# A change to a kernel

A Trainium2 kernel in Tile for eight cores. Each change is traced through the code before it is run; then its result is given, and at the end why.

## The inputs

From the reference program:

~~~python
kernel_name = 'mk_conv_preact_d2_conv_nhwc384_e50372'
~~~

The reference program's inputs, by name, type and shape, before any split over the cores:

~~~text
x: bfloat16 [16, 56, 56, 384]
L0_conv_w_h: bfloat16 [384, 384]
L0_conv_b_h: bfloat16 [384]
L0_conv_w_c: bfloat16 [384, 384]
L0_conv_b_c: bfloat16 [384]
L0_conv_w_r1: bfloat16 [384, 96]
L0_conv_b_r1: bfloat16 [96]
L0_conv_w_r2: bfloat16 [96, 1152]
L0_conv_b_r2: bfloat16 [1152]
L0_conv_w_p: bfloat16 [384, 384]
L0_conv_b_p: bfloat16 [384]
~~~

## The kernel

This version passes the check below.

~~~python
import numpy as np
import ml_dtypes
from concourse import bass, mybir
from concourse.libnrt import PhysicalAddress, logical_to_physical_core_id
from concourse.replica_groups import get_dma_mask_from_physical
BF = mybir.dt.bfloat16
F32 = mybir.dt.float32
ALU = mybir.AluOpType
ACTF = mybir.ActivationFunctionType
AX = mybir.AxisListType
G = [list(range(8))]
C = 384
HW = 3136
P = 112
NT = 28
T = 4
NG = NT // T
W0S = (0, 119, 247)
W1S = (138, 266, 384)
SLOTS = (
    [(0, 16 * k, 1, k) for k in range(3)]
    + [(0, 48 + 16 * k, 7, k) for k in range(3)]
    + [(0, 96 + 16 * k, 3, k) for k in range(2)]
    + [(1, 0, 3, 2)]
    + [(1, 16 + 16 * k, 5, k) for k in range(3)]
    + [(1, 64 + 16 * k, 0, k) for k in range(2)]
    + [(1, 96 + 16 * k, 4, k) for k in range(2)]
    + [(2, 0, 0, 2), (2, 32, 4, 2)]
)
SHIFT = (-2, -1, 0, 1, 2, 1, 0, -1)
EDGES = (
    (0, 0, 96, -1),
    (0, 96, 128, 1),
    (1, 0, 64, 1),
    (1, 64, 96, -2),
    (1, 96, 128, 2),
    (2, 0, 32, -2),
    (2, 32, 64, 2),
)
def input_shard_spec():
    return {"x": (("core_a", "core_b", "hbm"), None, None, None)}
def _bf(a):
    return np.ascontiguousarray(a).astype(ml_dtypes.bfloat16)
def _consts():
    b5 = np.zeros((P, 113), np.float32)
    for o in range(P):
        lo, hi = max(o % 56 - 2, 0), min(o % 56 + 2, 55)
        for i in range(lo, hi + 1):
            b5[o - o % 56 + i, o] = 60 // (hi - lo + 1)
    b5[:, 112] = 1.0
    ind = np.zeros((P, 3), np.float32)
    ind[:, 0] = 1.0
    ind[:56, 1] = 1.0
    ind[56:, 2] = 1.0
    ch = np.arange(C)
    gm = (ch[:, None] // 12 == ch[None, :] // 12).astype(np.float32)
    d = ch[:, None] - ch[None, :]
    c20 = ((d >= -10) & (d <= 9)).astype(np.float32)
    c20p = np.zeros((128, 3, 147), np.float32)
    for k in range(3):
        c20p[:, k, : W1S[k] - W0S[k]] = c20[128 * k : 128 * k + 128, W0S[k] : W1S[k]]
    perm = np.zeros((C, C), np.float32)
    for s, p0, res, k in SLOTS:
        for i in range(16):
            perm[8 * (16 * k + i) + res, 128 * s + p0 + i] = 1.0
    em = np.zeros((C, 5), np.float32)
    for c in range(C):
        s = SHIFT[c % 8]
        em[c, 4] = abs(s) / 56.0
        rows = {1: (3,), 2: (2, 3), -1: (0,), -2: (0, 1), 0: ()}[s]
        for r in rows:
            em[c, r] = 1.0 / HW
    def nat(a):
        return a.reshape(3, 128, -1).transpose(1, 0, 2)
    bfs = dict(b5=b5, ind=ind, gm=nat(gm), c20=c20p, perm=nat(perm), ident=np.eye(128, dtype=np.float32))
    return {k: _bf(v) for k, v in bfs.items()}, nat(em).astype(np.float32)
def low_bits(mask, n, rot=0):
    e = [i for i in range(16) if mask >> i & 1]
    e = [e[(rot + k) % len(e)] for k in range(n)]
    return sum(1 << i for i in e)
def kernel(tc, ins, outs):
    nc = tc.nc
    x, out = ins["x"], outs[0]
    V, A, PE = nc.vector, nc.scalar, nc.tensor
    pid = nc.sync.partition_id()
    S = 3
    E = 2
    NE = 8
    xd = x.rearrange("i h w c -> i (h w) c").rearrange("i (n p) c -> i p n c", p=P)
    ov = out.rearrange("i h w c -> (i h w) c").rearrange("(r i n p) c -> r i p n c", r=8, i=2, p=P)
    oa = out.rearrange("i h w c -> (i h w) c").rearrange("(r i n p) c -> i p r n c", r=8, i=2, p=P)
    cbf, emf = _consts()
    from contextlib import ExitStack
    with ExitStack() as es:
        cp = es.enter_context(tc.sbuf_pool(name="const", bufs=1))
        xp = es.enter_context(tc.sbuf_pool(name="xin", bufs=2))
        tp = es.enter_context(tc.sbuf_pool(name="xT", bufs=1))
        sp = es.enter_context(tc.sbuf_pool(name="S", bufs=1))
        yp = es.enter_context(tc.sbuf_pool(name="y", bufs=1))
        wp_ = es.enter_context(tc.sbuf_pool(name="work", bufs=2))
        sm = es.enter_context(tc.sbuf_pool(name="small", bufs=2))
        s1 = es.enter_context(tc.sbuf_pool(name="small1", bufs=1))
        rp = es.enter_context(tc.sbuf_pool(name="recv", bufs=1))
        pt = es.enter_context(tc.psum_pool(name="pt", bufs=2))
        pg = es.enter_context(tc.psum_pool(name="pg", bufs=1))
        pp = es.enter_context(tc.psum_pool(name="pp", bufs=2))
        pb = es.enter_context(tc.psum_pool(name="pb", bufs=1))
        pn = es.enter_context(tc.psum_pool(name="pn", bufs=1))
        xtiles = {}
        def load(i, g, eng):
            t = xp.tile([P, T, C], BF, name="xin")
            eng.dma_start(out=t[:], in_=xd[i][:, g * T : (g + 1) * T, :])
            xtiles[i, g] = t
        cst = {}
        for n in ("ident", "ind", "gm", "perm", "b5", "c20"):
            a = cbf[n]
            t = cp.tile(list(a.shape), BF, name=f"c_{n}")
            h = nc.inline_tensor(a, name=f"cd_{n}")
            nc.scalar.dma_start(out=t[:], in_=h[:])
            cst[n] = t
        em = cp.tile([128, 3, 5], F32, name="em")
        nc.scalar.dma_start(out=em[:], in_=nc.inline_tensor(emf, name="cd_em")[:])
        ident = cst["ident"]
        wt = {}
        for n, key in (("wh", "L0_conv_w_h"), ("wc", "L0_conv_w_c"), ("wp", "L0_conv_w_p")):
            t = cp.tile([128, 3, C], BF, name=n)
            nc.gpsimd.dma_start(out=t[:], in_=ins[key].rearrange("(k p) j -> p k j", p=128))
            wt[n] = t
        wr1 = cp.tile([128, 3, 96], BF, name="wr1")
        nc.gpsimd.dma_start(out=wr1[:], in_=ins["L0_conv_w_r1"].rearrange("(k p) j -> p k j", p=128))
        wr2 = cp.tile([96, 3 * C], BF, name="wr2")
        nc.gpsimd.dma_start(out=wr2[:], in_=ins["L0_conv_w_r2"][:, :])
        bias = {}
        for n, key in (("bh", "L0_conv_b_h"), ("bc", "L0_conv_b_c")):
            t = cp.tile([128, 3], BF, name=n)
            nc.gpsimd.dma_start(out=t[:], in_=ins[key].rearrange("(k p) -> p k", p=128))
            bias[n] = t
        br1 = cp.tile([96, 1], BF, name="br1")
        nc.gpsimd.dma_start(out=br1[:], in_=ins["L0_conv_b_r1"].rearrange("(p o) -> p o", o=1))
        br2 = cp.tile([128, 3, 3], BF, name="br2")
        nc.gpsimd.dma_start(out=br2[:], in_=ins["L0_conv_b_r2"].rearrange("(m p k) -> p m k", p=128, k=3))
        bp = cp.tile([1, C], BF, name="bp")
        nc.gpsimd.dma_start(out=bp[:], in_=ins["L0_conv_b_p"].rearrange("(o c) -> o c", o=1))
        br1f = cp.tile([96, 1], F32, name="br1f")
        V.tensor_copy(br1f[:], br1[:])
        ones = cp.tile([1, 128], BF, name="ones")
        V.memset(ones[:], 1.0)
        pbias = cp.tile([128, 3], F32, name="pbias")
        V.scalar_tensor_tensor(pbias[:], bias["bh"][:], 2.0, bias["bc"][:], op0=ALU.mult, op1=ALU.add)
        wcT = cp.tile([128, 3, C], BF, name="wcT")
        whT0 = cp.tile([128, 3, C], BF, name="whT0")
        whTs = cp.tile([128, 3, C], BF, name="whTs")
        V.memset(whT0[:], 0.0)
        V.memset(whTs[:], 0.0)
        def weight_prep():
            for kj in range(3):
                ps = pt.tile([128, C], BF, name="pt")
                for kc in range(3):
                    PE.transpose(ps[:, kc * 128 : kc * 128 + 128], wt["wc"][:, kc, kj * 128 : kj * 128 + 128], ident[:])
                A.copy(wcT[:, kj, :], ps[:])
                ps = pt.tile([128, C], BF, name="pt")
                for kc in range(3):
                    PE.transpose(ps[:, kc * 128 : kc * 128 + 128], wt["wh"][:, kc, kj * 128 : kj * 128 + 128], ident[:])
                pv = ps[:].rearrange("p (i e) -> p e i", e=8)
                w0 = whT0[:, kj, :].rearrange("p (i e) -> p e i", e=8)
                for e in (2, 6):
                    V.tensor_copy(w0[:, e, :], pv[:, e, :])
                for s, p0, res, k in SLOTS:
                    V.tensor_copy(whTs[:, kj, 128 * s + p0 : 128 * s + p0 + 16], pv[:, res, 16 * k : 16 * k + 16])
        def split(src, shape, name, n=2):
            hl = sm.tile(shape + [2], BF, name=name)
            lo = sm.tile(shape, F32, name=name + "l")
            idx = (slice(None),) * len(shape)
            V.tensor_copy(hl[idx + (0,)], src)
            V.tensor_tensor(lo[:], src, hl[idx + (0,)], op=ALU.subtract)
            V.tensor_copy(hl[idx + (1,)], lo[:])
            return hl
        Sx = [sp.tile([128, HW], BF, name=f"S{s}") for s in range(3)]
        V.memset(Sx[2][:], 0.0)
        V.memset(Sx[2][64:65, :], 1.0)
        V.memset(Sx[2][96:97, :], 1.0)
        xT = [tp.tile([128, 3, HW], BF, name="xT")] * 2
        y = [yp.tile([P, NT, C], BF, name=f"y{i}") for i in range(2)]
        q2 = [yp.tile([128, 3, NG, T * 113], BF, name="q")] * 2
        st = {}
        def stage_a(i):
            gram = pg.tile([128, 3, 133], F32, name="gram")
            for g in range(NG):
                load(i, g, nc.sync)
                xt = xtiles[i, g]
                for kt in range(3):
                    ps = pt.tile([128, T * P], BF, name="pt")
                    for t in range(T):
                        n = g * T + t
                        xb = xt[:, t, kt * 128 : kt * 128 + 128]
                        PE.transpose(ps[:, t * P : (t + 1) * P], xb, ident[:P, :P])
                        first = n == 0 and kt == 0
                        last = n == NT - 1
                        PE.matmul(gram[:, kt, 0:128], xb, xb, start=first, stop=last, skip_group_check=True)
                        PE.matmul(gram[:, kt, 128:129], xb, cst["ind"][:, 0:1], start=False, stop=last, skip_group_check=True)
                        if n == 0:
                            PE.matmul(gram[:, kt, 129:131], xb, cst["ind"][:, 1:3], start=False, stop=True, skip_group_check=True)
                        if last:
                            PE.matmul(gram[:, kt, 131:133], xb, cst["ind"][:, 1:3], start=False, stop=True, skip_group_check=True)
                    dst = xT[i][:, kt, g * T * P : (g + 1) * T * P]
                    if (g * 3 + kt) % 2:
                        V.tensor_copy(dst, ps[:])
                    else:
                        A.copy(dst, ps[:])
            for n, (s, p0, res, k) in enumerate(SLOTS):
                sh = SHIFT[res] * 56
                src = xT[i][res : 128 : 8, k, :]
                dst = Sx[s][p0 : p0 + 16, :]
                eng = nc.sync if n % 2 else nc.gpsimd
                if sh > 0:
                    eng.dma_start(out=dst[:, sh:], in_=src[:, : HW - sh])
                else:
                    eng.dma_start(out=dst[:, : HW + sh], in_=src[:, -sh:])
            cs = sm.tile([128, 3, 2], F32, name="cs")
            junk = s1.tile([128, 128], F32, name="junk")
            for kt in range(3):
                V.scalar_tensor_tensor(junk[:], gram[:, kt, 0:128], 1.0 / HW, ident[:], op0=ALU.mult, op1=ALU.mult, accum_out=cs[:, kt, 1:2])
            V.tensor_scalar(cs[:, :, 0:1], gram[:, :, 128:129], 1.0 / HW, None, op0=ALU.mult)
            ee = sm.tile([128, 3, 4], F32, name="ee")
            V.tensor_tensor(ee[:], gram[:, :, 129:133], em[:, :, 0:4], op=ALU.mult)
            es_ = sm.tile([128, 3], F32, name="es")
            V.tensor_reduce(es_[:], ee[:], axis=AX.X, op=ALU.add)
            csl = split(cs[:], [128, 3, 2], "csl")
            ps = pt.tile([128, 3, 4], F32, name="pt")
            for m in range(3):
                for k in range(3):
                    if abs(k - m) <= 1:
                        PE.matmul(ps[:, m, :], cst["gm"][:, k, m * 128 : m * 128 + 128], csl[:, k].rearrange("p a b -> p (a b)"),
                                  start=(m == 0 and k == 0), stop=True, skip_group_check=True)
            gs = sm.tile([128, 3, 2], F32, name="gs")
            V.tensor_reduce(gs[:], ps[:].rearrange("p m (a b) -> p m a b", a=2), axis=AX.X, op=ALU.add)
            V.tensor_scalar(gs[:], gs[:], 1.0 / 12, None, op0=ALU.mult)
            mrd = sm.tile([128, 3, 3], F32, name="mrd")
            V.tensor_copy(mrd[:, :, 0], gs[:, :, 0])
            var = sm.tile([128, 3], F32, name="var")
            V.tensor_tensor(var[:], gs[:, :, 0], gs[:, :, 0], op=ALU.mult)
            V.tensor_tensor(var[:], gs[:, :, 1], var[:], op=ALU.subtract)
            V.tensor_scalar(var[:], var[:], 0.0, 1e-5, op0=ALU.max, op1=ALU.add)
            A.activation(var[:], var[:], ACTF.Sqrt)
            V.reciprocal(mrd[:, :, 1], var[:])
            d = sm.tile([128, 3], F32, name="d")
            V.tensor_tensor(d[:], cs[:, :, 0], gs[:, :, 0], op=ALU.subtract)
            e2 = sm.tile([128, 3], F32, name="e2")
            V.tensor_tensor(e2[:], gs[:, :, 0], em[:, :, 4], op=ALU.mult)
            V.tensor_tensor(e2[:], es_[:], e2[:], op=ALU.subtract)
            V.tensor_tensor(mrd[:, :, 2], d[:], e2[:], op=ALU.subtract)
            u = sm.tile([128, 3, 2], BF, name="u")
            V.tensor_tensor(u[:, :, 0], mrd[:, :, 2], mrd[:, :, 1], op=ALU.mult)
            V.tensor_tensor(u[:, :, 1], d[:], mrd[:, :, 1], op=ALU.mult)
            pl = pt.tile([128, 3, 2], F32, name="pt")
            for m in range(3):
                for w, col in (("wh", 0), ("wc", 1)):
                    for k in range(3):
                        PE.matmul(pl[:, m, col : col + 1], wt[w][:, k, m * 128 : m * 128 + 128], u[:, k, col : col + 1],
                                  start=(m == 0 and k == 0 and col == 0), stop=(k == 2), skip_group_check=True)
            pls = sm.tile([128, 3, 2], F32, name="pls")
            V.tensor_copy(pls[:], pl[:])
            pool = sm.tile([128, 3], F32, name="pool")
            V.scalar_tensor_tensor(pool[:], pls[:, :, 0], 2.0, pls[:, :, 1], op0=ALU.mult, op1=ALU.add)
            poolb = sm.tile([128, 3], BF, name="poolb")
            V.tensor_tensor(poolb[:], pool[:], pbias[:], op=ALU.add)
            ps1 = pt.tile([96, 1], F32, name="pt")
            for k in range(3):
                PE.matmul(ps1[:], wr1[:, k, :], poolb[:, k : k + 1], start=(k == 0), stop=(k == 2))
            h1 = sm.tile([96, 1], BF, name="h1")
            A.activation(h1[:], ps1[:], ACTF.Gelu, bias=br1f[:])
            ps2 = pt.tile([128, 3, 3], F32, name="pt")
            w2v = wr2[:].rearrange("p (m c k) -> p m k c", m=3, k=3)
            for m in range(3):
                for k in range(3):
                    PE.matmul(ps2[:, m, k : k + 1], w2v[:, m, k, :], h1[:], start=(m == 0 and k == 0), stop=True, skip_group_check=True)
            lg = sm.tile([128, 3, 3], F32, name="lg")
            V.tensor_tensor(lg[:], ps2[:], br2[:], op=ALU.add)
            mx = sm.tile([128, 3], F32, name="mx")
            V.tensor_reduce(mx[:], lg[:], axis=AX.X, op=ALU.max)
            V.tensor_tensor(lg[:], lg[:], mx[:].unsqueeze(2).to_broadcast([128, 3, 3]), op=ALU.subtract)
            A.activation(lg[:], lg[:], ACTF.Exp)
            V.tensor_reduce(mx[:], lg[:], axis=AX.X, op=ALU.add)
            V.reciprocal(mx[:], mx[:])
            a2 = sm.tile([128, 3], F32, name="a2")
            V.tensor_tensor(a2[:], lg[:, :, 2], mx[:], op=ALU.mult)
            a01 = sm.tile([128, 3], F32, name="a01")
            V.tensor_tensor(a01[:], lg[:, :, 0], lg[:, :, 1], op=ALU.add)
            V.tensor_tensor(a01[:], a01[:], mx[:], op=ALU.mult)
            wa01 = s1.tile([128, 3, C], BF, name="wa01")
            wa2 = s1.tile([128, 3, C], BF, name="wa2")
            for k in range(3):
                V.tensor_scalar(wa01[:, k], wt["wp"][:, k], a01[:, k : k + 1], None, op0=ALU.mult)
                A.mul(wa2[:, k], wt["wp"][:, k], a2[:, k : k + 1])
            mrl = split(mrd[:, :, 0:2], [128, 3, 2], "mrl")
            ps3 = pt.tile([128, 3, 4], F32, name="pt")
            for m in range(3):
                for k in range(3):
                    PE.matmul(ps3[:, m, :], cst["perm"][:, k, m * 128 : m * 128 + 128], mrl[:, k].rearrange("p a b -> p (a b)"),
                              start=(m == 0 and k == 0), stop=(k == 2), skip_group_check=True)
            ms = sm.tile([128, 3, 2], F32, name="ms")
            V.tensor_reduce(ms[:], ps3[:].rearrange("p m (a b) -> p m a b", a=2), axis=AX.X, op=ALU.add)
            for s, p0, p1, sh in EDGES:
                n = abs(sh) * 56
                dst = Sx[s][p0:p1, 0:n] if sh > 0 else Sx[s][p0:p1, HW - n :]
                V.tensor_copy(dst, ms[p0:p1, s, 0:1].to_broadcast([p1 - p0, n]))
            Wx = sm.tile([128, 3, C], BF, name="Wx")
            Ws = sm.tile([128, 3, C], BF, name="Ws")
            for m in range(3):
                pw = pp.tile([128, C], F32, name="P")
                for k in range(3):
                    PE.matmul(pw[:], wcT[:, k, m * 128 : m * 128 + 128], wa2[:, k], start=(k == 0), stop=False)
                for k in range(3):
                    PE.matmul(pw[:], whT0[:, k, m * 128 : m * 128 + 128], wa01[:, k], start=False, stop=(k == 2))
                A.mul(Wx[:, m], pw[:], mrd[:, m, 1:2])
                V.tensor_tensor(Wx[:, m, m * 128 : m * 128 + 128], Wx[:, m, m * 128 : m * 128 + 128], ident[:], op=ALU.add)
                pw = pp.tile([128, C], F32, name="P")
                for k in range(3):
                    PE.matmul(pw[:], whTs[:, k, m * 128 : m * 128 + 128], wa01[:, k], start=(k == 0), stop=(k == 2))
                V.tensor_scalar(Ws[:, m], pw[:], ms[:, m, 1:2], None, op0=ALU.mult)
            nm = sm.tile([128, 3, 2], F32, name="nm")
            V.tensor_scalar(nm[:, :, 0], mrd[:, :, 0], -1.0, None, op0=ALU.mult)
            V.tensor_scalar(nm[:, :, 1], ms[:, :, 0], -1.0, None, op0=ALU.mult)
            nml = split(nm[:], [128, 3, 2], "nml")
            bv = sm.tile([128, 3, 2], F32, name="bv")
            t1 = sm.tile([128, 3], F32, name="t1")
            V.tensor_tensor(bv[:, :, 0], bias["bh"][:], a01[:], op=ALU.mult)
            V.tensor_tensor(t1[:], bias["bc"][:], a2[:], op=ALU.mult)
            V.tensor_tensor(bv[:, :, 0], bv[:, :, 0], t1[:], op=ALU.add)
            V.tensor_tensor(bv[:, :, 1], pls[:, :, 0], a01[:], op=ALU.mult)
            V.tensor_tensor(t1[:], pls[:, :, 1], a2[:], op=ALU.mult)
            V.tensor_tensor(bv[:, :, 1], bv[:, :, 1], t1[:], op=ALU.add)
            V.tensor_tensor(bv[:, :, 1], bv[:, :, 1], bv[:, :, 0], op=ALU.add)
            bvl = split(bv[:], [128, 3, 2], "bvl")
            pv_ = pt.tile([1, C], F32, name="pt")
            n = 0
            for k in range(3):
                for b in range(2):
                    PE.matmul(pv_[:], bvl[:, k, 1, b : b + 1], wt["wp"][:, k], start=(n == 0), stop=(n == 5))
                    n += 1
            vrow = s1.tile([1, C], F32, name="vrow")
            V.tensor_tensor(vrow[:], pv_[:], bp[:], op=ALU.add)
            gv = sm.tile([1, 32], F32, name="gv")
            V.tensor_reduce(gv[:], vrow[:].rearrange("p (g e) -> p g e", e=12), axis=AX.X, op=ALU.add)
            gvr = s1.tile([1, 32, 12], F32, name="gvr")
            V.tensor_scalar(gvr[:], gv[:].unsqueeze(2).to_broadcast([1, 32, 12]), 1.0 / 12, None, op0=ALU.mult)
            gvf = gvr[:].rearrange("p g e -> p (g e)")
            pr = pt.tile([1, C], F32, name="pt")
            n = 0
            for k in range(3):
                for b in range(2):
                    PE.matmul(pr[:], bvl[:, k, 0, b : b + 1], wt["wp"][:, k], start=(n == 0), stop=False)
                    PE.matmul(pr[:], nml[:, k, 0, b : b + 1], Wx[:, k], start=False, stop=False)
                    PE.matmul(pr[:], nml[:, k, 1, b : b + 1], Ws[:, k], start=False, stop=(n == 5))
                    n += 1
            brow = s1.tile([1, C], F32, name="brow")
            V.tensor_tensor(brow[:], pr[:], bp[:], op=ALU.add)
            V.tensor_tensor(brow[:], brow[:], gvf, op=ALU.subtract)
            bhi = s1.tile([1, C], BF, name="bhi")
            V.tensor_copy(bhi[:], brow[:])
            V.tensor_tensor(brow[:], brow[:], bhi[:], op=ALU.subtract)
            V.tensor_copy(Ws[64:65, 2, :], bhi[:])
            V.tensor_copy(Ws[96:97, 2, :], brow[:])
            gvh = s1.tile([1, 2, C], BF, name="gvh")
            V.tensor_copy(gvh[:, 0], gvf)
            V.tensor_tensor(gvr[:].rearrange("p g e -> p (g e)"), gvf, gvh[:, 0], op=ALU.subtract)
            V.tensor_copy(gvh[:, 1], gvf)
            mb_ = s1.tile([128, 3, 2, P], BF, name="mb_")
            for k in range(3):
                V.tensor_copy(mb_[:, k], nml[:, k, 0, :].unsqueeze(2).to_broadcast([128, 2, P]))
            pm = pt.tile([P, C], F32, name="pt")
            for b in range(2):
                PE.matmul(pm[:], ones[:, 0:P], gvh[:, b], start=(b == 0), stop=False, skip_group_check=True)
            pc = pp.tile([128, 3], F32, name="P")
            for m in range(3):
                for b in range(2):
                    PE.matmul(pc[:, m : m + 1], gvh[:, b, m * 128 : m * 128 + 128], ones[:, 0:1], start=(m == 0 and b == 0), stop=True, skip_group_check=True)
            pm2 = pp.tile([P, C], F32, name="P")
            for m in range(3):
                for b in range(2):
                    PE.matmul(pm2[:, m * 128 : m * 128 + 128], mb_[:, m, b], ident[:], start=(m == 0 and b == 0), stop=True, skip_group_check=True)
            m2b = sm.tile([P, C], F32, name="m2b")
            V.tensor_copy(m2b[:], pm[:])
            V.tensor_tensor(m2b[:], m2b[:], pm2[:], op=ALU.subtract)
            nm2 = sm.tile([128, 3], F32, name="nm2")
            V.tensor_tensor(nm2[:], nm[:, :, 0], pc[:], op=ALU.subtract)
            st[i] = dict(Wx=Wx, Ws=Ws, m2b=m2b, nm2=nm2)
        def stage_b(i, g):
            d = st[i]
            sq = wp_.tile([P, T, C], BF, name="sq")
            for t in range(T):
                n = g * T + t
                tok = slice(n * P, (n + 1) * P)
                ps = pp.tile([P, C], F32, name="P")
                for k in range(3):
                    PE.matmul(ps[:], xT[i][:, k, tok], d["Wx"][:, k], start=(k == 0), stop=False)
                PE.matmul(ps[:], Sx[0][:, tok], d["Ws"][:, 0], start=False, stop=False)
                PE.matmul(ps[:], Sx[1][:, tok], d["Ws"][:, 1], start=False, stop=False)
                PE.matmul(ps[:], Sx[2][0:97, tok], d["Ws"][0:97, 2], start=False, stop=True)
                A.activation(sq[:, t], ps[:], ACTF.Square)
                V.tensor_tensor(y[i][:, n], ps[:], d["m2b"][:], op=ALU.add)
            for k in range(3):
                pq = pb.tile([128, T, 113], F32, name="b5")
                for t in range(T):
                    PE.matmul(pq[:, t], sq[:, t, k * 128 : k * 128 + 128], cst["b5"][:], start=(t == 0), stop=True, skip_group_check=True)
                dst = q2[i][:, k, g, :]
                if k == 1:
                    V.tensor_scalar(dst, pq[:].rearrange("p t n -> p (t n)"), 1.0 / 60, None, op0=ALU.mult)
                else:
                    A.mul(dst, pq[:].rearrange("p t n -> p (t n)"), 1.0 / 60)
        def stage_v(i):
            d = st[i]
            ss = sm.tile([128, 3, 1], F32, name="ss")
            qv = q2[i][:].rearrange("p k g (t n) -> p k (g t) n", n=113)
            for k in range(3):
                V.tensor_reduce(ss[:, k], qv[:, k, :, 112], axis=AX.X, op=ALU.add)
            ssl = split(ss[:, :, 0], [128, 3], "ssl")
            ps = pt.tile([128, 3, 2], F32, name="pt")
            for m in range(3):
                for k in range(3):
                    if abs(k - m) <= 1:
                        PE.matmul(ps[:, m, :], cst["gm"][:, k, m * 128 : m * 128 + 128], ssl[:, k],
                                  start=(m == 0 and k == 0), stop=True, skip_group_check=True)
            v2 = sm.tile([128, 3], F32, name="v2")
            V.tensor_reduce(v2[:], ps[:], axis=AX.X, op=ALU.add)
            V.tensor_scalar(v2[:], v2[:], 60.0 / (12 * HW), 1e-5, op0=ALU.mult, op1=ALU.add)
            V.reciprocal(v2[:], v2[:])
            c2 = sm.tile([128, 3, 147], BF, name="c2")
            for k in range(3):
                V.tensor_scalar(c2[:, k], cst["c20"][:, k], v2[:, k : k + 1], None, op0=ALU.mult)
            d["c2"] = c2
        def stage_c(i, g):
            d = st[i]
            s2 = wp_.tile([128, 3, T * P], BF, name="s2")
            for k in range(3):
                pq = pb.tile([128, T, P], F32, name="b5")
                for t in range(T):
                    PE.matmul(pq[:, t], y[i][:, g * T + t, k * 128 : k * 128 + 128], cst["b5"][:, 0:P], start=(t == 0), stop=True, skip_group_check=True)
                A.activation(s2[:, k], pq[:].rearrange("p t n -> p (t n)"), ACTF.Square, bias=d["nm2"][:, k : k + 1], scale=1.0 / 60)
            rt_ = wp_.tile([P, T, C], BF, name="ratio")
            for t in range(T):
                nd = []
                for w in range(2):
                    ps = pn.tile([P, C], F32, name=f"nd{w}")
                    for k in range(3):
                        if w == 0:
                            lhs = s2[:, k, t * P : (t + 1) * P]
                        else:
                            lhs = q2[i][:, k, g, t * 113 : t * 113 + P]
                        PE.matmul(ps[:, W0S[k] : W1S[k]], lhs, d["c2"][:, k, 0 : W1S[k] - W0S[k]], start=(k == 0), stop=(k == 2), skip_group_check=True)
                    nd.append(ps)
                den = s1.tile([P, C], F32, name="den")
                V.reciprocal(den[:], nd[1][:])
                V.scalar_tensor_tensor(rt_[:, t], nd[0][:], 1e-36, den[:], op0=ALU.max, op1=ALU.mult)
            V.tensor_scalar(rt_[:], rt_[:], 1.0, None, op0=ALU.min)
            yt = y[i][:, g * T : (g + 1) * T]
            nc.gpsimd.tensor_tensor(yt, rt_[:], yt, op=ALU.add)
        rts = [rp.tile([P, 7, E * C], BF, name=f"rt{j}") for j in range(S)]
        def exchange(cc, k):
            data, cred = cc.sems[:S], cc.sems[S:]
            j = k % S
            i, g = divmod(k, NT // E)
            rt = rts[j]
            mine = y[i][:, g * E : (g + 1) * E, :]
            for arm in tc.SwitchCoreId([mybir.EngineType.Pool], n=128):
                r = arm.logical % 8
                base = arm.logical - r
                PA = [PhysicalAddress.from_phys(logical_to_physical_core_id(base + q, arm.node_id_4, trn_type="TRN2")) for q in range(8)]
                if r:
                    if k >= S:
                        cc.wait_inc(cred[j], 1, acquire_for_writing=[rt[:, r - 1]], block_collective=True)
                    m = get_dma_mask_from_physical(arm.pa.phys, PA[0].phys)
                    cc.remote_dma(rt[:, r - 1], mine.rearrange("p t c -> p (t c)"), remote_sem=data[j], pid=PA[0].pnc,
                                  routing_id=PA[0].rid, dma_engine_mask=low_bits(m, NE))
                else:
                    if k == 0:
                        cc.wait_entry_barrier(synchronizes=[rt[:]])
                    if k >= S:
                        for q in range(1, 8):
                            m = get_dma_mask_from_physical(arm.pa.phys, PA[q].phys)
                            cc.remote_sem_update(cred[j], pid=PA[q].pnc, routing_id=PA[q].rid,
                                                 dma_engine_mask=low_bits(m, 1, q), release=[rt[:]])
                    cc.wait_inc(data[j], 7 * NE, acquire=[rt[:]])
            with tc.If(pid == 0):
                for e in range(E):
                    nc.sync.dma_start(out=oa[i][:, 1:, g * E + e, :], in_=rt[:, :, e * C : (e + 1) * C])
                nc.sync.dma_start(out=ov[0][i][:, g * E : (g + 1) * E, :], in_=mine)
        weight_prep()
        stage_a(0)
        for g in range(NG):
            stage_b(0, g)
        stage_v(0)
        with tc.collective(replica_groups=G, shared_outs=[t[:] for t in rts], sems=2 * S) as cc:
            for i in range(2):
                for g in range(NG):
                    if i:
                        stage_c(1, g)
                    else:
                        stage_c(0, g)
                    for e in range(T // E):
                        exchange(cc, (i * NG + g) * (T // E) + e)
                    if i == 0 and g == 0:
                        stage_a(1)
                if i == 0:
                    for g in range(NG):
                        stage_b(1, g)
                    stage_v(1)
~~~

## The check

Each version is built for the chip and then run in the instruction-level simulator with its race detector on. The run must end, and the outputs must be finite and agree with the reference within bounds. A version can fail by a data race, a semaphore race, a deadlock, NaN or inf, wrong values, a read of memory that it has not written, or a refusal by the build. The simulator fills memory that was never written with NaN and refuses most reads of bytes that still belong to an earlier tile. Tile gives a tile its slot at its first write; tiles of one tag take their slots in the order in which the code first writes them, while other ready work may be reordered; a deadlock over slots is found when the kernel is built.

## Change 1, to the kernel above

~~~diff
--- before.py
+++ after.py
@@ -145,13 +145,14 @@
         V.tensor_copy(br1f[:], br1[:])
         ones = cp.tile([1, 128], BF, name="ones")
         V.memset(ones[:], 1.0)
+        tiny = cp.tile([128, 1], F32, name="tiny")
+        V.memset(tiny[:], 1e-30)
         pbias = cp.tile([128, 3], F32, name="pbias")
         V.scalar_tensor_tensor(pbias[:], bias["bh"][:], 2.0, bias["bc"][:], op0=ALU.mult, op1=ALU.add)
         wcT = cp.tile([128, 3, C], BF, name="wcT")
         whT0 = cp.tile([128, 3, C], BF, name="whT0")
         whTs = cp.tile([128, 3, C], BF, name="whTs")
-        V.memset(whT0[:], 0.0)
-        V.memset(whTs[:], 0.0)
+        nc.gpsimd.memset(whTs[:], 0.0)
         def weight_prep():
             for kj in range(3):
                 ps = pt.tile([128, C], BF, name="pt")
@@ -161,12 +162,12 @@
                 ps = pt.tile([128, C], BF, name="pt")
                 for kc in range(3):
                     PE.transpose(ps[:, kc * 128 : kc * 128 + 128], wt["wh"][:, kc, kj * 128 : kj * 128 + 128], ident[:])
-                pv = ps[:].rearrange("p (i e) -> p e i", e=8)
-                w0 = whT0[:, kj, :].rearrange("p (i e) -> p e i", e=8)
-                for e in (2, 6):
-                    V.tensor_copy(w0[:, e, :], pv[:, e, :])
-                for s, p0, res, k in SLOTS:
-                    V.tensor_copy(whTs[:, kj, 128 * s + p0 : 128 * s + p0 + 16], pv[:, res, 16 * k : 16 * k + 16])
+                A.copy(whT0[:, kj, :], ps[:])
+            pv = whT0[:].rearrange("p j (i e) -> p j e i", e=8)
+            for s, p0, res, k in SLOTS:
+                nc.gpsimd.tensor_copy(whTs[:, :, 128 * s + p0 : 128 * s + p0 + 16], pv[:, :, res, 16 * k : 16 * k + 16])
+            for e in (0, 1, 3, 4, 5, 7):
+                nc.gpsimd.memset(pv[:, :, e, :], 0.0)
         def split(src, shape, name, n=2):
             hl = sm.tile(shape + [2], BF, name=name)
             lo = sm.tile(shape, F32, name=name + "l")
@@ -176,9 +177,9 @@
             V.tensor_copy(hl[idx + (1,)], lo[:])
             return hl
         Sx = [sp.tile([128, HW], BF, name=f"S{s}") for s in range(3)]
-        V.memset(Sx[2][:], 0.0)
-        V.memset(Sx[2][64:65, :], 1.0)
-        V.memset(Sx[2][96:97, :], 1.0)
+        nc.gpsimd.memset(Sx[2][:], 0.0)
+        nc.gpsimd.memset(Sx[2][64:65, :], 1.0)
+        nc.gpsimd.memset(Sx[2][96:97, :], 1.0)
         xT = [tp.tile([128, 3, HW], BF, name="xT")] * 2
         y = [yp.tile([P, NT, C], BF, name=f"y{i}") for i in range(2)]
         q2 = [yp.tile([128, 3, NG, T * 113], BF, name="q")] * 2
@@ -437,7 +438,6 @@
                 for t in range(T):
                     PE.matmul(pq[:, t], y[i][:, g * T + t, k * 128 : k * 128 + 128], cst["b5"][:, 0:P], start=(t == 0), stop=True, skip_group_check=True)
                 A.activation(s2[:, k], pq[:].rearrange("p t n -> p (t n)"), ACTF.Square, bias=d["nm2"][:, k : k + 1], scale=1.0 / 60)
-            rt_ = wp_.tile([P, T, C], BF, name="ratio")
             for t in range(T):
                 nd = []
                 for w in range(2):
@@ -449,12 +449,14 @@
                             lhs = q2[i][:, k, g, t * 113 : t * 113 + P]
                         PE.matmul(ps[:, W0S[k] : W1S[k]], lhs, d["c2"][:, k, 0 : W1S[k] - W0S[k]], start=(k == 0), stop=(k == 2), skip_group_check=True)
                     nd.append(ps)
-                den = s1.tile([P, C], F32, name="den")
-                V.reciprocal(den[:], nd[1][:])
-                V.scalar_tensor_tensor(rt_[:, t], nd[0][:], 1e-36, den[:], op0=ALU.max, op1=ALU.mult)
-            V.tensor_scalar(rt_[:], rt_[:], 1.0, None, op0=ALU.min)
-            yt = y[i][:, g * T : (g + 1) * T]
-            nc.gpsimd.tensor_tensor(yt, rt_[:], yt, op=ALU.add)
+                den = wp_.tile([P, C], F32, name="den")
+                A.activation(den[:], nd[1][:], ACTF.Identity, bias=tiny[0:P, :])
+                rec = wp_.tile([P, C], F32, name="rec")
+                nc.gpsimd.tensor_scalar(rec[:], den[:], -1.0, None, op0=ALU.pow)
+                ra = wp_.tile([P, C], BF, name="ratio")
+                V.scalar_tensor_tensor(ra[:], nd[0][:], 1e-30, rec[:], op0=ALU.add, op1=ALU.mult)
+                yt = y[i][:, g * T + t]
+                V.tensor_tensor(yt, ra[:], yt, op=ALU.add)
         rts = [rp.tile([P, 7, E * C], BF, name=f"rt{j}") for j in range(S)]
         def exchange(cc, k):
             data, cred = cc.sems[:S], cc.sems[S:]
~~~

### Trace

1. The hunks, in order.
 - New const tile `tiny` [128,1] F32, memset to 1e-30 on VectorE.
 - `V.memset(whT0[:], 0.0)` goes, and the `whTs` memset moves to GpSimd.
 - `weight_prep`: one `A.copy(whT0[:, kj, :], ps[:])` per kj. After the kj loop, GpSimd copies `pv` slices of `whT0` into `whTs`, then GpSimd memsets residues 0, 1, 3, 4, 5, 7 of `whT0`.
 - Three `Sx[2]` memsets move to GpSimd.
 - `stage_c`: the [P,T,C] tile `ratio` goes. Per t there is now `den` (F32, pool work, bufs 2) written by ScalarE, `rec` (F32, work) by GpSimd pow, `ra` (BF, tag ratio, work) by VectorE, and the add into `y[i][:, g*T+t]` on VectorE. The min with 1.0 goes.

2. SBUF space. Removed: ratio 4·384·2 = 3072 B × 2 = 6144, and den 1536 × 1, 7680 in all. Added: den 1536 × 2, rec 1536 × 2, ratio 768 × 2 = 7680. The only net growth is `tiny`, 32 B padded. Total per partition, in 32-byte units: const 24064, xin 6144, xT 18816, S 18816, y 43008, q 19008, work 6144 + 5376 + 7680 = 19200, small 2 × 8352 = 16704, small1 13376 (den gone), recv 3 × 10752 = 32256. Sum 211392. The Trainium skill gives about 208 KiB usable, so about 1,400 B remain.

3. Does every element of `whT0` have a writer now that its memset is gone? `ps` is [128,C], filled by transposes kc = 0, 1, 2 at columns 0, 128, 256. `A.copy` writes all 384 columns of `whT0[:, kj, :]`, for kj = 0, 1, 2. Every byte is written.

4. Do the GpSimd copies see weights or zeros? The residue memsets are traced after all 18 SLOTS copies. Slot (0,0,1,0) reads `pv[:, :, 1, 0:16]`, columns 1, 9, ..., 121 of each kj, and writes `whTs[:, :, 0:16]`; the old code wrote the same elements per kj. A middle slot, (1,0,3,2), reads i 32..47 into columns 128..143. The last, (2,32,4,2), writes columns 288..303. Residues read are 0, 1, 3, 4, 5, 7, exactly those later zeroed; 2 and 6 stay, as the old `for e in (2, 6)` kept. The memset after a read is a WAR on one tile, which Tile tracks; both instructions cover all partitions, so each Q7 core touches only its own 16 partitions in order. Columns of `whTs` outside SLOTS keep the zero memset. `PE.matmul(... whT0 ...)` in `stage_a` reads the tile after those writes, a tracked RAW. The values match.

5. Legality of these forms. GpSimd cannot touch PSUM, by the Trainium skill. `pv` is now a view of the SBUF tile `whT0`, no longer of `ps`; the PSUM read is ScalarE's. `Sx[2][64:65]` and `[96:97]` start on partitions 64 and 96, both SBUF. Each access has three dims or fewer after partitions. Nothing is refused by these lines.

6. `Sx[2]` order. The whole-tile memset, the row memsets at 64 and 96, then the DMAs from `stage_a` (rows 0..15 and 32..47). Rows 64 and 96 overlap the first memset only on their own cores. The DMAs start after the whole-tile memset through Tile's WAW tracking. Rows 64 and 96 hold 1.0 when `Sx[2][0:97, tok]` is read.

7. `stage_c`, t = 0. `nd0` and `nd1` are written by three matmuls each; W0S/W1S windows 0:138, 119:266, 247:384 cover all 384 columns. `A.activation(den[:], nd[1][:], ACTF.Identity, bias=tiny[0:P, :])` reads the nd1 bank; VectorE reads the nd0 bank. The two sit in separate banks, since pt 2 + pg 1 + pp 2 + pb 1 + pn 2 = 8, so the two reads cannot collide. At t = 1 the matmul into nd1 must follow ScalarE's read, and into nd0 VectorE's; both are tile releases. `tiny` is written once over 128 partitions before any use.

8. Operands of the rest. `nc.gpsimd.tensor_scalar(rec[:], den[:], -1.0, None, op0=ALU.pow)` has SBUF on both sides. Whether Pool takes pow the Trainium skill does not say; no printed line forbids it, and this stays the residual doubt. `V.scalar_tensor_tensor` has one PSUM input and SBUF `rec`, within the one-PSUM rule. The final add has two SBUF inputs, both starting at partition 0.

9. Can `rec` become inf or NaN? den sums squares times the positive `c2`, so it is ≥ 0; plus 1e-30 it is positive, and 1/1e-30 = 1e30 is finite. An all-zero window gives (0 + 1e-30)·1e30 = 1. nd0 is a sum of squares, so dropping `max` leaves no negative.

10. Does losing the min with 1.0 alter values? y = ps + m2b, where m2b is gv plus the mean, and nm2 is minus the mean minus gv, so `s2` is the square of the windowed mean of ps, while q is the windowed mean of ps². Window weights 60//count are exact (20, 15, 12) and are divided by 60. The mean of a square is at least the square of the mean, so the ratio stays at or below 1 up to bf16 rounding, under about a percent in a rare element. 1e-30 against 1e-36 vanishes beside values of order one. The results agree.

11. In-place y. For group g, `pq` matmuls read `y[i][:, g*T+t, ...]` for all t and k before any add in program order; the add at t = 0 is a WAR that Tile holds. The next group reads other n. `exchange` then reads `mine`, two n of the group, through `cc.remote_dma` and `dma_start`. The writer is now VectorE where it was Pool, so the arm needs a cross-engine wait, which Tile derives from the tile access.

12. Pool is in the compute chain. Could a `wait_inc` block a `rec` it depends on? Exchange k reads y rows of group g, which need `rec` for that group, so its arm follows them. For k = 0 (g 0), core 0 waits 7·8 = 56 on data[0]; the others send after their own `rec`. For k = 3, cores wait on cred[0], sent by core 0 in its exchange 3, before core 0's own data wait. For k = 27, cred[0] likewise. No edge runs from a peer's later compute back to an earlier wait, so no cycle forms. Data and credit counts are unchanged.

13. Slots. den, rec and ratio have two slots, each released by a consumer in the same trip; t = 2 waits for t = 0's `rec` read, which depends on nothing later. No slot cycle.

14. Weighing: the riskiest new access is the VectorE write of y feeding the Pool-issued remote DMA, closed by the tracked read of `mine`; next is pow on Pool. No fault was followed to a failure, and a pass is forecast.

Verdict before the run: it passes the check (chance of passing: 82 in 100).

### Result

The version was refused by the build.

~~~text
AssertionError: tensor_scalar on nc.gpsimd: op0=pow and op1=bypass must each be one of bypass, add, subtract, mult, max, min, is_equal, is_gt, is_ge, is_le, is_lt, the Pool engine's TENSOR_SCALAR op set (neuron-cc: NCC_IXCG966 "Instruction engine check failed (Pool)"; a bit-vector op pair is a Vector-engine-only form there, NCC_IBIR766). not_equal and the bit-vector ops run on nc.vector.tensor_scalar; divide, pow, mod and abs_max on neither engine's tensor_scalar
~~~

## Why change 1 failed

Another version passed the same check. Against the failing version:

~~~diff
--- before.py
+++ after.py
@@ -147,6 +147,8 @@
         V.memset(ones[:], 1.0)
         tiny = cp.tile([128, 1], F32, name="tiny")
         V.memset(tiny[:], 1e-30)
+        neg1 = cp.tile([P, 1], F32, name="neg1")
+        nc.gpsimd.memset(neg1[:], -1.0)
         pbias = cp.tile([128, 3], F32, name="pbias")
         V.scalar_tensor_tensor(pbias[:], bias["bh"][:], 2.0, bias["bc"][:], op0=ALU.mult, op1=ALU.add)
         wcT = cp.tile([128, 3, C], BF, name="wcT")
@@ -451,10 +453,9 @@
                     nd.append(ps)
                 den = wp_.tile([P, C], F32, name="den")
                 A.activation(den[:], nd[1][:], ACTF.Identity, bias=tiny[0:P, :])
-                rec = wp_.tile([P, C], F32, name="rec")
-                nc.gpsimd.tensor_scalar(rec[:], den[:], -1.0, None, op0=ALU.pow)
+                nc.gpsimd.tensor_tensor(den[:], den[:], neg1[:].to_broadcast([P, C]), op=ALU.pow)
                 ra = wp_.tile([P, C], BF, name="ratio")
-                V.scalar_tensor_tensor(ra[:], nd[0][:], 1e-30, rec[:], op0=ALU.add, op1=ALU.mult)
+                V.scalar_tensor_tensor(ra[:], nd[0][:], 1e-30, den[:], op0=ALU.add, op1=ALU.mult)
                 yt = y[i][:, g * T + t]
                 V.tensor_tensor(yt, ra[:], yt, op=ALU.add)
         rts = [rp.tile([P, 7, E * C], BF, name=f"rt{j}") for j in range(S)]
~~~

The refused line is `nc.gpsimd.tensor_scalar(rec[:], den[:], -1.0, None, op0=ALU.pow)`. The rule comes from the message: on the Pool engine, `tensor_scalar` accepts `op0` and `op1` only from bypass, add, subtract, mult, max, min and five comparisons (is_equal, is_gt, is_ge, is_le and is_lt); not_equal is not among them. Here `op1` is bypass, which is allowed; `op0` is pow, which is not. The message adds that pow is on neither engine's `tensor_scalar`, so the same instruction on VectorE would also be outside the set. The assertion is raised when the instruction is built, so operand shapes, pool slots and ordering play no part.

The repair replaces that call with `nc.gpsimd.tensor_tensor(den[:], den[:], neg1[:].to_broadcast([P, C]), op=ALU.pow)`. The exponent becomes a second tensor input, `neg1`, [P,1], filled with -1.0 by a GpSimd memset and broadcast along the free dimension. That form passed the build and the simulator. It cures the fault rather than hiding it: the same reciprocal of `den` is still computed on GpSimd, through an instruction that the builder takes with pow. The result is now written in place, so the tag `rec` disappears and the later `scalar_tensor_tensor` reads `den[:]`.

On a chip. The build refuses this version, so no program exists and nothing reaches a chip.

The trace in hindsight. Step 8 quoted the right line but did not settle it. It checked that both operands lie in SBUF, added "no printed line forbids it", and left pow as "the residual doubt". The forecast of a pass then treated missing permission almost as permission. The printed code could have raised the alarm: the parent kernel uses pow nowhere, divides only through `V.reciprocal`, and its one GpSimd compute call is an add in `tensor_tensor`. A new ALU op, in an instruction form that the parent kernel never issues on GpSimd, had no precedent. The exact op set is in the message; 82 was too high. Step 14 ranked pow second, behind a write already ordered by tile tracking.

Step 3's conclusion and step 2's sum do not bear on the result. Step 6 is false where it says that rows 64 and 96 overlap the first memset "only on their own cores": a Pool compute instruction counts its Q7 cores from the operand's start partition, so each one-row memset runs on core 0, while cores 4 and 6 write those rows in the whole-tile memset. Their order needs a wait on the first memset, which the step did not show; this played no part in the refusal, and the repaired version keeps those lines and passed. Step 10 says the ratio stays at or below 1 up to bf16 rounding; the repaired version also omits the min and passed, which supports that for these inputs. No second fault was named.

To carry over. When a change moves an elementwise step to GpSimd `tensor_scalar`, check the ALU op itself against that engine's set for that instruction form, not only the operands' memory; pow is refused there, while the `tensor_tensor` form with a broadcast exponent was accepted here.
